# A change to a kernel

A Trainium2 kernel in raw Bass. Each change is traced through the code before it is run; then its result is given, and at the end why.

## The inputs

From the reference program:

~~~python
kernel_name = 'mk_gnn_preln_d4_gnn_r32_960b0e'
~~~

The reference program's inputs, by name, type and shape:

~~~text
x: float32 [3125, 64]
src: int32 [50000]
dst: int32 [50000]
edge_attr_32: float32 [50000, 32]
edge_type_16: int32 [50000]
edge_type_8: int32 [50000]
L0_gnn_weight: float32 [16, 64, 64]
L1_gnn_W_l: float32 [64, 64]
L1_gnn_b_l: float32 [64]
L1_gnn_W_r: float32 [64, 64]
L2_gnn_w1: float32 [160, 64]
L2_gnn_b1: float32 [64]
L2_gnn_w2: float32 [64, 64]
L2_gnn_b2: float32 [64]
L2_gnn_w3: float32 [128, 64]
L2_gnn_b3: float32 [64]
L2_gnn_w4: float32 [64, 64]
L2_gnn_b4: float32 [64]
L2_gnn_gamma: float32 [64]
L2_gnn_beta: float32 [64]
L3_gnn_rule_ids: int32 [4]
L3_gnn_W_r: float32 [8, 64, 64]
L3_gnn_Wq_w: float32 [64, 64]
L3_gnn_Wq_bias: float32 [64]
L3_gnn_Wk_w: float32 [192, 64]
L3_gnn_Wk_bias: float32 [64]
L3_gnn_rule_emb: float32 [32, 64]
L3_gnn_bias: float32 [64]
L3_gnn_ln_g: float32 [64]
L3_gnn_ln_b: float32 [64]
~~~

## The kernel

This version passes the check below. Parts that the changes do not touch are left out, as marked.

~~~python
import concourse.bass as bass
from concourse import mybir
from contextlib import ExitStack
P = 128
SG = 8
def network(nc, a, out, N, E):
    fp32, i32, bf16 = mybir.dt.float32, mybir.dt.int32, mybir.dt.bfloat16
    ALU, ACT = mybir.AluOpType, mybir.ActivationFunctionType
# ... lines 9 to 14 stand in the diff
    R3 = a["L3_gnn_W_r"].shape[0]
    NR = a["L3_gnn_rule_ids"].shape[0]
    TE = -(-E // P)
    TN = -(-N // P)
    SLOTS = -(-(TE + TN - 1) // (2 * SG)) * 2 * SG
    G = SLOTS // SG
    SC = -(-SLOTS // P)
    NT = TN + 1
    assert NT % 2 == 0 and SLOTS - (TE + TN - 1) <= 1 and G % 2 == 0
    M = NT // 2
    C = NT * D
    ELAST = E - (TE - 1) * P
    NLAST = N - (TN - 1) * P
    EPS = 1e-5
    ctx = ExitStack()
    with ctx:
        def sb(name, shape, dt=fp32):
            return ctx.enter_context(nc.sbuf_tensor(name, shape, dt))
# ... lines 33 to 42 left out
        table3_d = dram("table3", (NT * P, R3 * 2 * D))
        drel_d = dram("slot_node", (SLOTS, P), bf16)
        ea_slot_d = dram("edge_attr_by_slot", (SLOTS, P * ED))
        src_d = dram("tile_source", (SC * P, P))
        W = D + 1
        PIECES = (16, 16, 12, 8)
        FIRST = [sum(PIECES[:c]) for c in range(len(PIECES))]
        START = [SG * f for f in FIRST]
        ROWS_OF = [SG * n for n in PIECES]
        flat = sb("flat", [P, SLOTS * D])
        values = flat[:, 0:2 * P * W].rearrange("p (s d) -> p s d", d=W)
        taken = [0]
        def early(rows_, shape, dt=fp32):
            n = 1
            for k in shape:
# ... lines 58 to 64 stand in the diff
                return x
            names = "abcd"[:len(shape)]
            return x.rearrange(f"p ({' '.join(names)}) -> p {' '.join(names)}", **dict(zip(names, shape)))
        PLACES = 64
        got = early(P, [PLACES * W])
        ident = sb("ident", [P, P])
# ... lines 71 to 76 left out
        fill_i = early(1, [2 * P], i32)
        zero_i = early(1, [P], i32)
# ... lines 79 to 95 left out
        rule_ids = sb("rule_ids", [NR, 1], i32)
        rule_rows = sb("rule_rows", [NR, D])
        ruleT = sb("ruleT", [D, NR])
        key_rule = sb("key_rule", [P, NR])
        rel_sum = sb("rel_sum", [P, R3])
        rel_key = sb("rel_key", [P, R3, D])
        def row(name, t0=0, t1=NT):
            return rows[:, ROWS.index(name), :].unsqueeze(1).broadcast_to([P, t1 - t0, D])
        dst_rows = early(P, [SC, P], i32)
        reach_i = sb("reach_i", [P, SC], i32)
        reach = sb("reach", [P, SC])
        slot_t = sb("slot_t", [P, SC])
        slot_n = sb("slot_n", [P, SC])
# ... lines 109 to 121 stand in the diff
        xs = sb("xs", [P, NT, D])
        h = sb("h", [P, NT, D])
        uvT = sb("uvT", [P, 3 * C])
        u = uvT[:, 0:C].rearrange("p (t d) -> p t d", d=D)
        v = uvT[:, C:2 * C].rearrange("p (t d) -> p t d", d=D)
        hT = uvT[:, 2 * C:3 * C].rearrange("p (m k) -> p m k", k=P)
# ... lines 128 to 133 left out
        qn_room = sb("qn", [P, (NT - 1) * (D + NR) + P])
        qn = qn_room[:, 0:NT * (D + NR)].rearrange("p (t c) -> p t c", c=D + NR)
        h_parts = uvT[:, 0:3 * C // 2].bitcast(bf16).rearrange("p (a t d) -> p a t d", a=3, d=D)
        h_rest = uvT[:, 3 * C // 2:5 * C // 2].rearrange("p (t d) -> p t d", d=D)
        RING = 4
        TG = -(-TE // SG)
# ... lines 140 to 149 stand in the diff
        ea_room = early(P, [2 * SG * ED])
        ea = ea_room.rearrange("p (b k) -> p b k", b=2)
        tile_idx1 = ea_room[:, 0:TE].bitcast(i32)
# ... lines 153 to 159 stand in the diff
        base = sb("base", [P, SC * P])
        rule_e = sb("rule_e", [P, P, NR])
        pack = early(P, [SC, 4, P], i32)
        dprev = early(P, [SC, P], i32)
        dnext = early(P, [SC, P], i32)
        work = [early(P, [SC, P]) for _ in range(3)]
        drel_rows = early(P, [SC, P // 2]).bitcast(bf16)
        ps = ctx.enter_context(nc.psum_tensor("ps", [P, 4096], fp32))
        acc = ps[:, 0:2048]
        aux = ps[:, 2048:4096]
# ... lines 170 to 180 left out
        PICK, CH = 3, 5
        BINS, BIN = 2 * TN // CH, CH * PICK * P // 2
        assert TN % CH == 0 and src_oh_at + BINS * BIN <= taken[0] and 2 * PICK * P <= M * P
        src_oh = flat[:, src_oh_at:src_oh_at + BINS * BIN].bitcast(bf16).rearrange("p (q t k) -> p q t k", q=BINS, t=CH)
        src_row = uT.rearrange("p m k -> p (m k)")[:, 0:2 * PICK * P].rearrange("p (b k) -> p b k", b=2)
        top, fore, back = [sb(name, [P, P]) for name in ("top", "fore", "back")]
        carry_f = sb("carry_f", [1, P + 1])
        carry_b = sb("carry_b", [1, P + 1])
        carry_col = sb("carry_col", [P, 2])
        drop = sb("drop", [1, 1])
# ... lines 191 to 199 stand in the diff
        bqk = early(P, [NR])
        b23 = early(P, [D])
        mean_col = early(P, [1])
        pre = early(P, [NT, D])
        pre2 = early(P, [NT, D])
        src_rows = early(P, [SC, P])
        HALVES = ((0, 16), (16, NT))
        assert 8 < M <= 16 and M * P + 2 * NR * M <= 2048
        def pair(name):
            return paired[:, PAIRS.index(name), :]
        def part(x, t0, t1):
            return x[:, t0:t1, :]
        PITCH, SHIFT = 73, 3
# ... lines 213 to 218 stand in the diff
        assert KEPT + WIDE - W + ROWS_OF[LAST] * WIDE <= 2 * P * W
        padded = flat[:, KEPT + WIDE - W:KEPT + WIDE - W + ROWS_OF[LAST] * WIDE]
        padded_rows = padded.rearrange("p (s d) -> p s d", d=WIDE)
        def room_of(n):
            return SHIFT + PITCH * n - ASIDE * (n % 7 == 6)
        assert ASIDE <= WIDE - W and all(room_of(n) // 512 == (room_of(n) + WIDE - 1) // 512 for n in range(NT))
        qr_ps = [ps[:, 2048 + 1024 * k:2048 + 1024 * (k + 1)].rearrange("p (q s c) -> p q s c", q=2, s=4) for k in range(2)]
        assert QR <= P
# ... lines 227 to 229 left out
        def tiles(x):
            return x[:, 0:C].rearrange("p (t d) -> p t d", t=NT)
        S = {}
        def s(name):
            if name not in S:
                S[name] = sem(name)
            return S[name]
        for name in ("init", "const", "scratch", "x_in", "weights", "dst_in", "dve"):
            s(name)
        gat = [s(f"gathered{b}") for b in range(RING)]
        tile_gat = [s(f"tiles_gathered{b}") for b in range(TRING)]
# ... lines 241 to 245 left out
        NB = G // RING
        assert G % RING == 0
        def loaded(engine, row_, largest):
            _, values_ = nc.values_load_multi_w_load_instructions(
                row_, engines=[engine], min_val=0, max_val=largest,
                skip_runtime_bounds_check_because="counted on the chip from the destinations")
            return values_
        def slot_tiles(engine, g):
# ... lines 254 to 259 stand in the diff
        def picks_of(k):
# ... lines 261 to 268 stand in the diff
            for g in range(G):
                step(g, g % RING, G - g)
        def landed(eng, l, g, b):
            eng.wait_ge(gat[b], ((l - 2) * NB + 1) * PER + (g - b) * (PER // RING))
        BIG, FAR = 1e38, 2.0 ** 20
        def chunk(eng, c, step):
            for lg in range(PIECES[c]):
                step(FIRST[c] + lg, lg, lg % RING, PIECES[c] - lg)
        def summed(c, lg, left):
# ... lines 278 to 281 left out
            if c == 2:
                once = PIECES[c] - RING
# ... lines 284 to 313 left out
        for j, name in enumerate(ROWS):
# ... lines 315 to 319 left out
        def _(sp):
            full = (TE - 1) * P
            sp.dma_start(xs[:, 0:TN - 1, :], a["x"][0:(TN - 1) * P, :].rearrange("(t p) d -> p t d", p=P)).then_inc(s("x_in"), 16)
            sp.wait_ge(s("xs_clear"), 1)
            sp.dma_start(xs[0:NLAST, TN - 1, :], a["x"][(TN - 1) * P:N, :]).then_inc(s("x_in"), 16)
            sp.dma_start(dst_rows[:, 0:SC - 1, :], a["dst"][0:(SC - 1) * P * P].rearrange("(c p k) -> p c k", p=P, k=P)).then_inc(s("dst_in"), 16)
# ... lines 326 to 332 stand in the diff
                sp.dma_start(tile_pack[TE - 1 - (SC - 1) * P:TE - (SC - 1) * P, j, SC - 1, 0:ELAST], a[name][full:E].unsqueeze(0)).then_inc(s("tiles_in"), 16)
            dflat = dst_d.rearrange("t k -> (t k)")
            sp.dma_start(dflat[1:E + 1].rearrange("(p k) -> p k", k=E // 16), a["dst"].rearrange("(p k) -> p k", k=E // 16)).then_inc(s("scratch"), 16)
            for j, name in enumerate(("src", "dst", "edge_type_16", "edge_type_8")):
                sp.dma_start(pack_d[0:TE - 1, j * P:(j + 1) * P], a[name][0:full].rearrange("(t k) -> t k", k=P)).then_inc(s("scratch"), 16)
                sp.dma_start(pack_d[TE - 1:TE, j * P:j * P + ELAST], a[name][full:E].unsqueeze(0)).then_inc(s("scratch"), 16)
            for j, f in enumerate((zero_i, fill_i, zero_i, zero_i)):
                sp.dma_start(pack_d[TE - 1:TE, j * P + ELAST:(j + 1) * P], f[0:1, 0:P - ELAST]).then_inc(s("scratch"), 16)
            for q in range(2):
                sp.dma_start(w0[q * D:(q + 1) * D], a["L0_gnn_weight"].rearrange("r i o -> i r o")).then_inc(s("w0_in"), 16)
            def table_out(l, n, b, table):
                sp.wait_ge(s("tabA"), NT * l + n + 1)
                sp.wait_ge(s("tabB"), NT * l + n + 1)
                sp.dma_start(table[bass.ds(n * P, P), :], stage[:, b, :]).then_inc(tab[b], 16)
# ... lines 347 to 354 left out
            sp.dma_start(ea_d[E:TE * P, :].rearrange("n d -> (n d)").unsqueeze(0), zeros[0:1, :].unsqueeze(1).broadcast_to([1, (TE * P - E) * ED // 512, 512])).then_inc(s("ea_scratch"), 16)
            sp.wait_ge(s("work"), 1)
            for c in range(SC):
                sp.dma_start(drel_d[START[c]:START[c] + ROWS_OF[c], :], drel_rows[0:ROWS_OF[c], c, :]).then_inc(s("drel_out"), 16)
            sp.wait_ge(s("tile_work"), 1)
# ... lines 360 to 362 left out
            for c in range(SC):
                sp.wait_ge(s("ea_taken"), 16 * (c + 1))
                sp.dma_start(ea_slot_d[START[c]:START[c] + ROWS_OF[c], :], ea_rows[0:ROWS_OF[c], :]).then_inc(s("ea_slot_out"), 16)
            def plain_table(src_, table, signal, count):
                for k, (t0, t1) in enumerate(HALVES):
                    sp.wait_ge(s(signal), count + k)
                    sp.dma_start(table[t0 * P:t1 * P, :].rearrange("(t p) d -> p t d", p=P), part(src_, t0, t1)).then_inc(s("plain_table_out"), 16)
# ... lines 370 to 376 left out
            for q in range(2, PICKS):
                sp.wait_ge(s("src_oh"), TN // CH * (q - 1))
# ... lines 379 to 383 left out
            def drow_in(k, g, b):
                sp.wait_ge(s("ohT"), k * G + g + 1)
# ... lines 386 to 397 left out
            sp.dma_start(out[HALVES[1][0] * P:(TN - 1) * P, :].rearrange("(t p) d -> p t d", p=P), xs[:, HALVES[1][0]:TN - 1, :]).then_inc(s("stored"), 16)
            sp.dma_start(out[(TN - 1) * P:N, :], xs[0:NLAST, TN - 1, :]).then_inc(s("stored"), 16)
            sp.wait_ge(s("stored"), 48)
        @block.gpsimd
        def _(pool):
            nc.gpsimd.iota(iota_n[:], pattern=[[1, P]], base=0, channel_multiplier=0, allow_small_or_imprecise_dtypes=True).then_inc(s("const"), 1)
            nc.gpsimd.iota(iota_tile[:], pattern=[[P, SC]], base=0, channel_multiplier=1, allow_small_or_imprecise_dtypes=True).then_inc(s("const"), 1)
            for c in range(SC):
                nc.gpsimd.iota(iota_slot[:, c:c + 1], pattern=[[1, 1]], base=START[c], channel_multiplier=1, allow_small_or_imprecise_dtypes=True).then_inc(s("const"), 1)
            nc.gpsimd.iota(iota_p[:], pattern=[[1, 1]], base=0, channel_multiplier=1, allow_small_or_imprecise_dtypes=True).then_inc(s("const"), 1)
            nc.gpsimd.iota(iota_node[:], pattern=[[P, NT]], base=0, channel_multiplier=1, allow_small_or_imprecise_dtypes=True).then_inc(s("const"), 1)
            nc.gpsimd.memset(ident[:], 0.0).then_inc(s("ident0"), 1)
# ... lines 410 to 415 left out
            pool.dma_start(dflat[E + 1:(TE + 1) * P].unsqueeze(0), fill_i[0:1, 0:(TE + 1) * P - E - 1]).then_inc(s("scratch_fill"), 16)
# ... lines 417 to 420 left out
            for c in range(SC):
                n = min(P, SLOTS - START[c])
                at_ = bass.IndirectOffsetOnAxis(ap=slot_ti[0:n, c:c + 1], axis=0)
                nc.gpsimd.indirect_dma_start(pack[0:n, c, :, :].rearrange("p a k -> p (a k)"), None, pack_d[:, :], at_).then_inc(s("packed"), 16)
                nc.gpsimd.indirect_dma_start(dprev[0:n, c, :], None, dst_d[:, :], at_).then_inc(s("packed"), 16)
                nc.gpsimd.indirect_dma_start(dnext[0:n, c, :], None, dst_d[:, :], at_, element_offset=2).then_inc(s("packed"), 16)
            def gather(l, g, table, dest, idx):
                b = g % RING
                for j in range(SG):
                    at_ = bass.IndirectOffsetOnAxis(ap=idx[:, g * SG + j:g * SG + j + 1], axis=0)
                    nc.gpsimd.indirect_dma_start(dest[:, b, j, :], None, table, at_).then_inc(gat[b], 16)
            pool.wait_ge(s("tables_made"), 1)
# ... lines 433 to 439 stand in the diff
                if g >= TRING:
                    pool.wait_ge(s("used"), g - TRING + 3 + 3)
                gather_tiles(0, g, table0_d.rearrange("n (r d) -> (n r) d", d=D), lambda p: got0[:, p, 0:D], tile_idx0)
                if g in TAKE_EA:
# ... lines 444 to 447 left out
                    nc.gpsimd.indirect_dma_start(ea_rows[0:ROWS_OF[c], :], None, ea_d.rearrange("(t e) d -> t (e d)", e=P),
                                                 bass.IndirectOffsetOnAxis(ap=slot_ti[0:ROWS_OF[c], c:c + 1], axis=0)).then_inc(s("ea_taken"), 16)
            pool.wait_ge(s("weights"), NW)
            nc.gpsimd.indirect_dma_start(rule_rows[:], None, a["L3_gnn_rule_emb"][:, :],
                                         bass.IndirectOffsetOnAxis(ap=rule_ids[:, 0:1], axis=0)).then_inc(s("rule_rows"), 16)
            pool.wait_ge(s("plain_table_out"), 32)
            for g in range(TG):
                if g >= TRING:
                    pool.wait_ge(s("used"), G + g - TRING + 3 + 3)
                gather_tiles(1, g, table1_d[:, :], lambda p: got0[:, p, 0:D], tile_idx1)
            pool.wait_ge(s("plain_table_out"), 64)
            for g in range(G):
                if g >= RING:
                    pool.wait_ge(s("used"), 2 * G + g - RING + 3)
# ... lines 462 to 474 stand in the diff
            chain = [0]
            def link(ins):
                chain[0] += 1
                ins.then_inc(s("dve"), 1)
                dve.wait_ge(s("dve"), chain[0])
            V.memset(xs[:, TN - 1:NT, :], 0.0).then_inc(s("xs_clear"), 1)
# ... lines 481 to 485 left out
            V.memset(tile_pack[:, :, SC - 1, :], 0).then_inc(s("init"), 1)
            def stage_free(eng, l, n):
                before = l * len(range(n % 4, NT, 4)) + n // 4
                if before:
                    eng.wait_ge(tab[n % 4], 16 * before)
# ... lines 491 to 499 left out
            def deviation(between=None):
# ... lines 501 to 504 left out
                V.tensor_scalar(var[:], var[:], 1.0 / D, EPS, ALU.mult, ALU.add).then_inc(s("var"), 1)
# ... lines 506 to 512 left out
            def rectified():
                deviation()
                for t0, t1 in HALVES:
                    V.scalar_tensor_tensor(part(h, t0, t1), part(v, t0, t1), 0.0, each(std, t0, t1), ALU.max, ALU.mult).then_inc(s("h"), 1)
# ... lines 517 to 526 left out
            link(V.memset(pack[:, SC - 1, :, :], 0))
            dve.sem_inc(s("pack_clear"), 1)
            dve.wait_ge(s("reach_row"), 1)
            for c in range(SC):
                link(V.tensor_scalar(work[0][:, :, :].rearrange("p c k -> p (c k)"), aux[:, 1024:1024 + SC * P], iota_slot[:, c:c + 1], None, ALU.is_lt, ALU.add, accum_out=slot_t[:, c:c + 1]))
            link(V.tensor_copy(slot_ti[:], slot_t[:]))
            link(V.tensor_scalar(reach_i[:], slot_ti[:], PLACES - 1, None, ALU.bitwise_and))
            link(V.tensor_scalar(slot_place[:], reach_i[:], float(W), None, ALU.mult))
            link(V.tensor_tensor(slot_n[:], iota_slot[:], slot_t[:], ALU.subtract))
            V.tensor_scalar(slot_n128[:], slot_n[:], float(P), None, ALU.mult).then_inc(s("slot_t"), 1)
            for n in range(EARLY):
                table_half(n)
# ... lines 539 to 546 stand in the diff
            V.memset(zeros[:], 0.0).then_inc(s("init_w"), 1)
            V.memset(w1c[:], 0.0).then_inc(s("init_w"), 1)
            V.memset(paired, 0.0).then_inc(s("init_w"), 1)
            V.memset(wqk, 0.0).then_inc(s("init_w"), 1)
# ... lines 551 to 559 stand in the diff
            link(V.tensor_scalar(valid[:], work[2], 0.0, None, ALU.is_ge))
            link(V.tensor_scalar(seg_start[:], work[2], float(P - 1), None, ALU.is_le))
            link(V.tensor_tensor(valid[:], valid[:], seg_start[:], ALU.mult))
            for seg, other in ((seg_start, dprev), (seg_end, dnext)):
                link(V.tensor_tensor(seg[:], dst_, other, ALU.not_equal))
                link(V.tensor_tensor(seg[:], seg[:], valid[:], ALU.mult))
# ... lines 566 to 572 stand in the diff
            dve.sem_inc(s("tables_made"), 1)
            def segment_bounds():
                link(V.tensor_scalar(valid[:], valid[:], 2.0 * BIG, -BIG, ALU.mult, ALU.add))
                link(V.tensor_scalar(seg_start[:], seg_start[:], -BIG, None, ALU.mult))
                link(V.tensor_scalar(seg_end[:], seg_end[:], -BIG, None, ALU.mult))
                for c in range(SC):
                    V.tensor_tensor_scan(open_s[:, c, :], zeros[:, 0:P], seg_start[:, c, :], 0.0, ALU.add, ALU.min)
                    link(V.tensor_tensor_scan(open_e[:, c, ::-1], zeros[:, 0:P], seg_end[:, c, ::-1], 0.0, ALU.add, ALU.min))
                link(V.tensor_scalar(aside[:, 0:1], slot_n[:, LAST:SC], 6.0, float(ASIDE), ALU.is_equal, ALU.mult))
                for n in range(13, NT, 7):
                    link(V.tensor_scalar(drop_b[:], slot_n[:, LAST:SC], float(n), float(ASIDE), ALU.is_equal, ALU.mult))
                    link(V.tensor_tensor(aside[:, 0:1], aside[:, 0:1], drop_b[:], ALU.add))
# ... lines 585 to 590 stand in the diff
                link(V.tensor_copy(row_open[:].rearrange("o e c k -> o (e c k)"), aux[0:1, 0:2 * SC * P]))
# ... lines 592 to 597 stand in the diff
                for c in range(1, SC):
                    link(V.tensor_scalar(held[:, 0, c - 1, :], iota_node[:], low_b[:, 0, c:c + 1], carried[:, c:c + 1], ALU.is_equal, ALU.mult))
                link(V.tensor_scalar(held[:, 1], held[:, 0], -1.0, 1.0, ALU.mult, ALU.add))
                link(V.memset(carry_f[:], -BIG))
                link(V.memset(carry_b[:], -BIG))
            def onehots(g, b):
                for j in range(SG):
                    last = V.tensor_scalar(oh[:, b, j, :], iota_n[:], drel[:, bass.ds(g * SG + j, 1)], None, ALU.is_equal)
                last.then_inc(s("oh"), 1)
            def onehots_T(k, g, b):
                dve.wait_ge(drows[b], (k * G // 2 + 1) * 16 + (g - b) * 8)
                V.tensor_scalar(ohT[:, b], drow[:, b], iota_p[:, 0:1], None, ALU.is_equal).then_inc(s("ohT"), 1)
            def first_layer():
                for g in range(G):
                    dve.wait_ge(s("used"), g + 1)
                    onehots(g, g % 2)
            def sources(q, b):
                dve.wait_ge(srcs[b], 8 * (q - b) + 16)
                for c in range(TN // CH):
                    dve.wait_ge(s("src_used"), TN // CH * q + c + 1)
                    for k in range(CH):
                        last = V.tensor_scalar(src_oh[:, 5 * b + c, k, :], src_row[:, b], iota_node[:, CH * c + k:CH * c + k + 1], None, ALU.is_equal)
                    last.then_inc(s("src_oh"), 1)
            def picked(q, b):
                dve.wait_ge(s("src_used"), TN // CH * (q + 3))
                first = ((q + 1) * 2 * SG + 2 * SG - PICK) % PLACES
                V.tensor_reduce(got0[:, first:first + PICK, 0:D], picked_ps[b].rearrange("p k a d -> p k d a"), AX, ALU.add).then_inc(s("picked"), 1)
            def mean_layer():
                for i in range(G // 2):
# ... lines 627 to 629 left out
                    dve.wait_ge(s("used"), G + 2 * i + 1)
# ... lines 631 to 633 left out
                    dve.wait_ge(s("used"), G + 2 * i + 2)
# ... lines 635 to 640 left out
            dve.wait_ge(s("used"), 2 + G)
# ... lines 642 to 696 left out
            V.tensor_tensor(h_parts[:, 2], h_rest, h_parts[:, 1], ALU.subtract).then_inc(s("qn"), 1)
# ... lines 698 to 703 left out
            dve.wait_ge(s("used"), 2 + 2 * G)
            for t0, t1 in HALVES:
                V.tensor_tensor(part(u, t0, t1), part(tiles(acc), t0, t1), each(rcnt, t0, t1), ALU.mult).then_inc(s("u"), 1)
# ... lines 707 to 730 left out
            def before2(g, b):
                dve.wait_ge(s("eb_ps"), g + 1)
                onehots_T(0, g, b)
                dve.wait_ge(s("used"), 2 * G + g + 1)
# ... lines 735 to 744 left out
            dve.wait_ge(s("used"), 2 + 3 * G)
# ... lines 746 to 759 left out
            for n in range(NT):
                dve.wait_ge(s("node_mm"), 17 + (n >= HALVES[1][0]))
                stage_free(dve, 1, n)
                V.tensor_tensor(stage[:, n % 4, :].rearrange("p (r q d) -> p r q d", q=2, d=D)[:, :, 1, :],
                                aux[:, n * D:(n + 1) * D].unsqueeze(1).broadcast_to([P, R3, D]), rel_key[:], ALU.add).then_inc(s("tabA"), 1)
            for k, (t0, t1) in enumerate(HALVES):
                dve.wait_ge(s("node_mm"), 19 + k)
                V.tensor_tensor(qn[:, t0:t1, 0:D], part(tiles(aux), t0, t1), row("L3_gnn_Wq_bias", t0, t1), ALU.add).then_inc(s("qn"), 1)
            V.tensor_tensor(qn[:, :, D:QR], aux[:, M * P:M * P + NT * NR].rearrange("p (t r) -> p t r", r=NR),
                            bqk.unsqueeze(1).broadcast_to([P, NT, NR]), ALU.add).then_inc(s("qn"), 1)
            def before3(g, b):
# ... lines 771 to 782 stand in the diff
                dve.wait_ge(s("used"), 3 * G + w + 1)
                for j in range(SG):
                    last = V.tensor_scalar(oh[:, b % 2, j, :], iota_n[:], drel[:, bass.ds(w * SG + j, 1)], base[:, bass.ds(w * SG + j, 1)], ALU.is_equal, ALU.mult)
                last.then_inc(s("oh"), 1)
            def last_weights_of(k):
                w = FIRST[LAST] + k
                dve.wait_ge(s("used"), 3 * G + (w + 1 if k < 2 else FIRST[LAST] + 2 if k < 4 else w - 1))
                for j in range(SG):
                    last = V.tensor_scalar((oh, ohT)[k % 4 // 2][:, k % 2, j, :], iota_n[:], drel[:, bass.ds(w * SG + j, 1)], base[:, bass.ds(w * SG + j, 1)], ALU.is_equal, ALU.mult)
                last.then_inc(s("oh"), 1)
# ... lines 793 to 800 left out
            def mix(c):
# ... lines 802 to 826 left out
                V.tensor_scalar(prob[:, 0:n, :], prob[:, 0:n, :], 0.0, None, ALU.min).then_inc(s("exp_in"), 1)
# ... lines 828 to 831 left out
                if c:
# ... lines 833 to 835 left out
                    dve.wait_ge(s("used"), 2 + 3 * G + FIRST[c])
# ... lines 837 to 840 left out
            dve.sem_inc(s("scored"), 2)
            dve.sem_inc(s("prod"), 2)
# ... lines 843 to 848 left out
            dve.wait_ge(s("used"), 2 + 4 * G)
# ... lines 850 to 860 left out
        def _(act):
            A = nc.scalar
            roots, moved, squares = [0], [0], [0]
            def root():
                for t0, t1 in HALVES:
                    squares[0] += 1
                    act.wait_ge(s("centred"), squares[0])
                    A.activation(part(u, t0, t1), part(v, t0, t1), ACT.Square).then_inc(s("squared"), 1)
                roots[0] += 1
                act.wait_ge(s("var"), roots[0])
                A.activation(std[:], var[:], ACT.Sqrt).then_inc(s("std"), 1)
            def take_transposed(dest):
                for m in range(0, M, 4):
                    n = min(4, M - m)
                    act.wait_ge(s("T_ps"), moved[0] + 1)
                    A.copy(dest[:, m:m + n, :], tp[moved[0] % 2][:, 0:n * P].rearrange("p (m k) -> p m k", m=n)).then_inc(s("T_sb"), 1)
# ... lines 877 to 883 left out
            for n in range(NT):
# ... lines 885 to 888 left out
                if n >= EARLY:
                    act.wait_ge(s("tab_ps"), 2 * n + 1)
                    A.copy(stage[:, n % 4, 0:512], acc[:, at_:at_ + 512]).then_inc(s("tabA"), 1)
                act.wait_ge(s("tab_ps"), 2 * n + 2)
                A.copy(stage[:, n % 4, 512:1024], acc[:, at_ + 512:at_ + 1024]).then_inc(s("tabB"), 1)
# ... lines 894 to 896 left out
            for k, (t0, t1) in enumerate(HALVES):
                act.wait_ge(s("elu_in"), 1 + k)
                A.activation(part(v, t0, t1), part(v, t0, t1), ACT.Exp).then_inc(s("elu_exp"), 1)
            root()
            take_transposed(hT)
            def take_ea(g, b):
                act.wait_ge(s("eaT_ps"), g + 3)
                act.wait_ge(s("eb_ps"), g + 1)
                A.copy(eaT[:, b % 2], tp[b % 2][:, 0:2 * P].rearrange("p (q k) -> p q k", q=2)).then_inc(s("eaT_sb"), 1)
            def step2(g, b, left):
# ... lines 907 to 909 left out
                act.wait_ge(s("used"), 2 * G + g + 1)
                A.activation(msg[:, b % 2], got1[:, b], ACT.Silu).then_inc(s("silu"), 1)
# ... lines 912 to 914 left out
            act.wait_ge(s("used"), 2 + 3 * G)
            t0, t1 = HALVES[1]
            A.copy(part(u, t0, t1), part(tiles(acc), t0, t1)).then_inc(s("u_second"), 1)
            take_transposed(uT)
            for k, (t0, t1) in enumerate(HALVES):
                act.wait_ge(s("silu_in"), 1 + k)
                A.activation(part(u, t0, t1), part(v, t0, t1), ACT.Silu).then_inc(s("silu_out"), 1)
# ... lines 922 to 925 left out
            for n in range(NT):
                act.wait_ge(s("tab_ps"), 2 * NT + n + 1)
                stage_free(1, n)
                A.copy(stage[:, n % 4, :].rearrange("p (r q d) -> p r q d", q=2, d=D)[:, :, 0, :],
# ... lines 930 to 943 stand in the diff
                if c == LAST:
                    act.wait_ge(s("used"), 2 + 3 * G + FIRST[LAST - 1])
                    A.copy(flat[:, KEPT:KEPT + WIDE - W], zeros[:, 0:WIDE - W])
                    for lg in range(PIECES[LAST]):
                        A.copy(padded_rows[:, lg * SG:(lg + 1) * SG, W:WIDE], zeros[:, 0:SG * (WIDE - W)].rearrange("p (s d) -> p s d", s=SG))
                    A.activation(padded_rows[:, :, D:W], zeros[:, 0:ROWS_OF[LAST]].unsqueeze(2), ACT.Copy, bias=1.0).then_inc(s("padding"), 1)
                chunk(act, c, step3(c))
                act.wait_ge(s("exp_in"), c + 1)
                if c:
                    A.activation(drop[:], drop[:], ACT.Exp, scale=float(D) ** -0.5).then_inc(s("drop"), 1)
                A.activation(prob[:, 0:n, :], prob[:, 0:n, :], ACT.Exp, scale=float(D) ** -0.5).then_inc(s("exp_out"), 1)
            root()
        @block.tensor
        def _(pe):
            T = nc.tensor
# ... lines 959 to 963 left out
            pe.sem_inc(s("qr_ps"), 2)
            pe.sem_inc(s("src_used"), 2 * TN // CH)
            pe.wait_ge(s("const"), 9)
            pe.wait_ge(s("reach"), 1)
            for c in range(SC):
                last = T.matmul(aux[:, 1024 + c * P:1024 + (c + 1) * P], reach[:, c:c + 1].broadcast_to([P, P]), ident[:], start=True, stop=True)
            last.then_inc(s("reach_row"), 1)
            def node_transposes(src, *ready):
                for m in range(0, M, 4):
# ... lines 973 to 976 left out
                    for j in range(m, min(M, m + 4)):
                        last = T.transpose(tp[moved[0] % 2][:, (j - m) * P:(j - m + 1) * P], part(src, 2 * j, 2 * j + 2).rearrange("p t d -> p (t d)"), ident[:])
                    last.then_inc(s("T_ps"), 1)
                    moved[0] += 1
            def node_products(dest, lhs, w, more=None):
                for k, (t0, t1) in enumerate(HALVES):
                    pe.wait_ge(s("T_sb"), moved[0] - (2, 0)[k])
                    for m in range(t0 // 2, t1 // 2):
                        last = T.matmul(dest[:, m * P:(m + 1) * P], lhs[:, m, :], w, start=True, stop=True)
                        if more is not None:
                            last = T.matmul(dest[:, M * P + 2 * NR * m:M * P + 2 * NR * (m + 1)], lhs[:, m, :], more, start=True, stop=True)
                    last.then_inc(s("node_mm"), 1)
# ... lines 989 to 1006 left out
            def sum_into_nodes(b, n, rows_):
                for j in range(SG):
                    last = T.matmul(acc[:, bass.ds(n[j] * D, D)], oh[:, b, j, :], rows_[:, j, :], start=False, stop=True, skip_group_check=True)
                last.then_inc(s("used"), 1)
            def pick(q, b):
                pe.wait_ge(s("picked"), q + 1)
                for c in range(TN // CH):
                    pe.wait_ge(s("src_oh"), TN // CH * q + c + 1)
                    for k in range(CH):
                        t = CH * c + k
                        for j in range(PICK):
                            last = T.matmul(picked_ps[b][:, j], src_oh[:, 5 * b + c, k, j * P:(j + 1) * P], h_parts[:, :, t, :],
                                            start=(t == 0 and j % 2 == 0), stop=(t == TN - 1), skip_group_check=True)
                    last.then_inc(s("src_used"), 1)
            def gathered_sums(l):
                pitch, shift, width = ((PITCH, SHIFT, W), (D, 0, D))[l]
                def step(g, b, left):
# ... lines 1024 to 1026 left out
                    place = slot_places(PE_, g)
                    pe.wait_ge(s("oh"), l * G + g + 1)
# ... lines 1029 to 1032 left out
                    for j in range(SG):
                        last = T.matmul(acc[:, bass.ds(n[j] * pitch + shift, width)], oh[:, b % 2, j, :], got[:, bass.ds(place[j], width)],
                                        start=False, stop=True, skip_group_check=True)
                    last.then_inc(s("used"), 1)
# ... lines 1037 to 1043 left out
            for c in range(SC):
                T.transpose(aux[0:1, START[c]:START[c] + P], slot_n[:, c:c + 1], ident[:])
                last = T.transpose(aux[0:1, 512 + START[c]:512 + START[c] + P], slot_place[:, c:c + 1], ident[:])
            last.then_inc(s("rows_ps"), 1)
            for n in range(EARLY, LATE):
                table_ps(0, n)
            def rows_to_columns(j, rows_, first):
                for c in range(SC):
                    last = T.transpose(aux[:, 512 * j + first[c]:512 * j + first[c] + P], rows_[:, c, :], ident[:])
# ... lines 1053 to 1063 stand in the diff
            pe.wait_ge(s("tabB"), NT)
            pe.wait_ge(s("tables_made"), 1)
            rows_to_columns(0, work[0], START)
            clear_sums()
            pe.wait_ge(s("bounds"), 1)
# ... lines 1069 to 1074 stand in the diff
            pe.wait_ge(s("bounds"), 2)
            T.matmul(aux[:, 1536:1536 + 2 * SC], low_T[:].broadcast_to([2 * SC, P]), ident[0:2 * SC, 0:2 * SC], start=True, stop=True).then_inc(s("bounds_ps"), 1)
            gathered_sums(0)
            node_transposes(h[:], *both("h", 3))
# ... lines 1079 to 1081 left out
            for q, rows_ in enumerate((wl_rows, wr_rows)):
                T.transpose(aux[:, q * D:(q + 1) * D], rows_[:].rearrange("o q i -> o (q i)"), ident[0:D, 0:D])
            T.transpose(aux[0:D, 128:128 + P], w2, ident[:])
            T.transpose(aux[:, 256:256 + P], pair("wq"), ident[:])
            pe.wait_ge(s("rule_rows"), 16)
            T.matmul(aux[0:D, 1024:1024 + NR], rule_rows[:], ident[0:NR, 0:NR], start=True, stop=True)
            pe.wait_ge(s("rel_sum"), 1)
            for r in range(R3):
                last = T.matmul(aux[:, 512 + r * D:512 + (r + 1) * D], rel_sum[0:D, r:r + 1].broadcast_to([D, P]), wk2[:], start=True, stop=True)
            last.then_inc(s("prep_ps"), 1)
# ... lines 1092 to 1094 left out
            T.matmul(aux[:, 1664:1664 + NR], wk3[:].rearrange("p q d -> p (q d)"), ruleT[:], start=True, stop=True).then_inc(s("prep_ps"), 1)
            pe.wait_ge(s("prep"), 2)
            T.matmul(aux[:, 1024:1024 + NR], wqT, key_rule[:], start=True, stop=True)
            T.matmul(aux[:, 1024 + NR:1024 + 2 * NR], bq_col.broadcast_to([D, P]), key_rule[0:D, :], start=True, stop=True).then_inc(s("prep_ps"), 1)
            pe.wait_ge(s("prep"), 3)
            node_products(aux, hT, pair("wr"))
            pe.wait_ge(s("qn"), 1)
# ... lines 1102 to 1114 left out
            def ea_T(g, b):
                pe.wait_ge(eas[b % 2], 16 + (g - b % 2) * 8)
                for q in range(2):
                    last = T.transpose(tp[b % 2][:, q * P:(q + 1) * P], ea[:, b % 2, q * P:(q + 1) * P], ident[:])
                last.then_inc(s("eaT_ps"), 1)
            def edges2(g, b, n):
                pe.wait_ge(s("ohT"), g + 3)
                pe.wait_ge(s("eaT_sb"), g + 1)
                for q in range(2):
                    T.matmul(eb[b % 2][:, 256 * q:256 * q + 256], eaT[:, b % 2, q, :], w1c.rearrange("p s d -> p (s d)"), start=True, stop=False, skip_group_check=True)
                    for j in range(4 * q, 4 * q + 4):
                        last = T.matmul(eb[b % 2][:, j * D:(j + 1) * D], ohT[:, b % 2, j, :], v[:, bass.ds(n[j], 1), :].rearrange("p t d -> p (t d)"), start=False, stop=True, skip_group_check=True)
                last.then_inc(s("eb_ps"), 1)
            tiles_of = {0: slot_tiles(PE_, 0)}
            def step2(g, b, left):
# ... lines 1130 to 1138 left out
                pe.wait_ge(s("oh"), 2 * G + g + 1)
# ... lines 1140 to 1157 left out
            pe.wait_ge(s("qn"), 4)
            def query(g, b, n):
                pe.wait_ge(s("ohT"), G + g + 3)
                pe.wait_ge(s("prod"), g + 1)
                for j in range(SG):
                    last = T.matmul(qr_ps[g % 2][:, j // 4, j % 4], ohT[:, b % 2, j, :], qn_room[:, bass.ds(n[j] * QR, P)], start=True, stop=True)
                last.then_inc(s("qr_ps"), 1)
            def weigh(w, lw, b, n=None):
                n = n or slot_tiles(PE_, w)
                pe.wait_ge(s("oh"), 3 * G + w + 1)
                pe.wait_ge(s("values"), w + 1)
                for j in range(SG):
                    last = T.matmul(acc[:, bass.ds(n[j] * PITCH + SHIFT, W)], oh[:, b % 2, j, :], values[:, bass.ds(lw * SG + j, 1), :].rearrange("p s d -> p (s d)"),
                                    start=False, stop=True, skip_group_check=True)
                last.then_inc(s("used"), 1)
# ... lines 1173 to 1180 left out
            def mix(c):
                n = ROWS_OF[c]
                pe.wait_ge(s("scored"), 2 + FIRST[c] + PIECES[c])
                T.transpose(room[0][0:n, 0:P], base[:, START[c]:START[c] + n], ident[:]).then_inc(s("sm_ps"), 1)
                pe.wait_ge(s("sm"), 3 * c + 1)
                T.transpose(room[1][0:1, 0:n], fore[0:n, P - 1:P], ident[0:n, 0:n])
                T.transpose(room[2][0:1, 0:n], back[0:n, 0:1], ident[0:n, 0:n]).then_inc(s("sm_ps"), 1)
                pe.wait_ge(s("sm"), 3 * c + 2)
                T.matmul(room[3][0:n, 0:1], carry_f[0:1, 0:n], ident[0:1, 0:1], start=True, stop=True)
                T.matmul(room[3][0:n, 1:2], carry_b[0:1, 1:n + 1], ident[0:1, 0:1], start=True, stop=True).then_inc(s("sm_ps"), 1)
                pe.wait_ge(s("sm"), 3 * c + 3)
                T.transpose(room[0][:, 0:n], top[0:n, :], ident[0:n, 0:n]).then_inc(s("sm_ps"), 1)
                if c:
                    pe.wait_ge(s("drop"), c)
                    T.matmul(room[1][:, 0:1], drop[:].broadcast_to([1, P]), ident[0:1, 0:1], start=True, stop=True).then_inc(s("drop_ps"), 1)
# ... lines 1196 to 1201 left out
            for k in range(PIECES[LAST]):
# ... lines 1203 to 1205 left out
                pe.wait_ge(s("oh"), 3 * G + w + 1)
                pe.wait_ge(s("values"), w + 1)
                for j in range(SG):
                    last = T.matmul(acc[:, bass.ds(at_[j], WIDE)], (oh, ohT)[k % 4 // 2][:, k % 2, j, :],
                                    flat[:, bass.ds(from_left[j] + (KEPT + WIDE - W - ASIDE + (k * SG + j) * WIDE), WIDE)],
                                    start=False, stop=True, skip_group_check=True)
                last.then_inc(s("used"), 1)
# ... lines 1213 to 1216 left out
def kernel(**inputs):
# ... lines 1218 to 1223 left out
    N, E = arrays["x"].shape[0], arrays["src"].shape[0]
# ... lines 1225 to 1227 left out
~~~

## The check

Each version is built for the chip and then run in the instruction-level simulator with its race detector on. The run must end, and the outputs must be finite and agree with the reference within bounds. A version can fail by a data race, a semaphore race, a deadlock, NaN or inf, wrong values, a read of memory that it has not written, or a refusal by the build. The simulator fills memory that was never written with NaN and refuses most reads of bytes that still belong to an earlier tile.

## Change 1, to the kernel above

~~~diff
--- before.py
+++ after.py
@@ -9,6 +9,7 @@
     AX = mybir.AxisListType.X
     PE_ = mybir.EngineType.PE
     SP_ = mybir.EngineType.SP
+    DVE_, ACT_ = mybir.EngineType.DVE, mybir.EngineType.Activation
     D = a["x"].shape[1]
     ED = a["edge_attr_32"].shape[1]
     R0 = a["L0_gnn_weight"].shape[0]
@@ -58,7 +59,7 @@
                 n *= k
             x = flat[0:rows_, taken[0]:taken[0] + n]
             taken[0] += n
-            assert taken[0] <= SLOTS * (D - 2)
+            assert taken[0] <= SLOTS * (D - 3)
             if dt != fp32:
                 x = x.bitcast(dt)
             if len(shape) == 1:
@@ -109,13 +110,13 @@
         slot_n128 = sb("slot_n128", [P, SC])
         slot_ti = sb("slot_ti", [P, SC], i32)
         slot_place = sb("slot_place", [P, SC])
-        slot_row = flat[0:1, SLOTS * (D - 2):SLOTS * D].bitcast(i32).rearrange("o (g k j) -> o g k j", k=2, j=SG)
+        slot_row = flat[0:1, SLOTS * (D - 3):SLOTS * D].bitcast(i32).rearrange("o (g k j) -> o g k j", k=3, j=SG)
         slot_aside = sb("slot_aside", [1, 2, PIECES[-1], SG], i32)
         aside = sb("aside", [P, 2])
         drel = sb("drel", [P, SLOTS])
         tile_idx0 = early(P, [TE], i32)
         idx1 = early(P, [SLOTS], i32)
-        idx3 = sb("idx3", [P, SLOTS], i32)
+        tile_idx3 = sb("tile_idx3", [P, TE], i32)
         seg_start = sb("seg_start", [P, SC, P])
         seg_end = sb("seg_end", [P, SC, P])
         valid = sb("valid", [P, SC, P])
@@ -140,10 +141,9 @@
         TRING = PLACES // SG
         got0 = got.rearrange("p (t d) -> p t d", d=W)
         got1 = got[:, 0:RING * SG * D].rearrange("p (b s d) -> p b s d", b=RING, s=SG)
-        assert TRING * SG >= TN + 4 * SG and PLACES * W >= 4 * SC * P and TE <= SC * P
-        tile_pack = got[:, 0:2 * SC * P].bitcast(i32).rearrange("p (a c k) -> p a c k", a=2, c=SC)
-        tile_work = got[:, 2 * SC * P:4 * SC * P].rearrange("p (a c k) -> p a c k", a=2, c=SC)
-        got3 = uvT[:, 0:RING * SG * 2 * D].rearrange("p (b s d) -> p b s d", b=RING, s=SG)
+        assert TRING * SG >= TN + 4 * SG and PLACES * W >= 6 * SC * P and TE <= SC * P
+        tile_pack = got[:, 0:3 * SC * P].bitcast(i32).rearrange("p (a c k) -> p a c k", a=3, c=SC)
+        tile_work = got[:, 3 * SC * P:6 * SC * P].rearrange("p (a c k) -> p a c k", a=3, c=SC)
         oh = sb("oh", [P, 2, SG, P])
         drow = sb("drow", [P, 2, SG, P], bf16)
         ohT = sb("ohT", [P, 2, SG, P])
@@ -153,7 +153,6 @@
         src_oh_at = taken[0]
         eaT = early(P, [2, 2, P])
         msg = sb("msg", [P, 2, SG, D])
-        prod = msg[:, 0].rearrange("p (q s) d -> p q s d", q=2)
         stage = early(P, [4, R0 * D])
         ea_rows = stage.rearrange("p b k -> p (b k)")
         assert P * ED == 4 * R0 * D
@@ -191,9 +190,10 @@
         drop_b = sb("drop_b", [P, 1])
         rescale = sb("rescale", [P, NT])
         den = sb("den", [P, NT])
-        prob = flat[:, 2 * P * W:2 * P * W + P * NR].rearrange("p (s r) -> p s r", r=NR)
-        prob_m = flat[:, 2 * P * W + P * NR:2 * P * W + 2 * P * NR].rearrange("p (s r) -> p s r", r=NR)
-        assert 2 * P * W + 2 * P * NR <= SLOTS * (D - 2)
+        prob = uvT[:, 0:P * NR].rearrange("p (s r) -> p s r", r=NR)
+        prob_m = uvT[:, P * NR:2 * P * NR].rearrange("p (s r) -> p s r", r=NR)
+        RING3 = 2 * P * W
+        assert RING3 + PLACES * 2 * D <= SLOTS * (D - 3) and 2 * P * NR <= C
         PAIRS = ("wk1", "w1a", "w1b", "w3a", "wq", "wl", "wr", "w23", "w4", "centre")
         paired = early(P, [len(PAIRS), P])
         wqk = early(P, [2 * NR])
@@ -213,6 +213,7 @@
         assert all((SHIFT + PITCH * n) // 512 == (SHIFT + PITCH * n + W - 1) // 512 for n in range(NT)) and SHIFT + PITCH * NT <= 2048
         mixed = acc[:, SHIFT:SHIFT + PITCH * NT].rearrange("p (t d) -> p t d", d=PITCH)
         QR = D + NR
+        AT3 = 1536 + 4 * SC
         WIDE, ASIDE = 127, 56
         LAST = SC - 1
         KEPT = (PIECES[LAST - 1] * SG) * W
@@ -254,6 +255,8 @@
             return loaded(engine, slot_row[0:1, g, 0, :], NT - 1)
         def slot_places(engine, g):
             return loaded(engine, slot_row[0:1, g, 1, :], (PLACES - 1) * W)
+        def slot_places3(engine, g):
+            return loaded(engine, slot_row[0:1, g, 2, :], (PLACES - 1) * 2 * D)
         def tiles_in(k):
             return min(SG, TE - k * SG)
         PICKS = 22
@@ -261,8 +264,10 @@
             return PICK if k % 2 and 1 <= k // 2 <= PICKS else 0
         def tiles_landed(eng, l, k):
             b = k % TRING
-            of_layer = sum(tiles_in(q) for q in range(b, TG, TRING))
-            eng.wait_ge(tile_gat[b], 16 * (l * of_layer + sum(tiles_in(q) - l * picks_of(q) for q in range(b, k + 1, TRING))))
+            def gathered_in(n, q):
+                return tiles_in(q) - (picks_of(q) if n == 1 else 0)
+            of_layers = sum(gathered_in(n, q) for n in range(l) for q in range(b, TG, TRING))
+            eng.wait_ge(tile_gat[b], 16 * (of_layers + sum(gathered_in(l, q) for q in range(b, k + 1, TRING))))
         EARLY = 6
         TAKE_EA = (12, 22, 32, 42)
         def groups(eng, step):
@@ -326,7 +331,7 @@
             sp.wait_ge(s("init"), INIT)
             sp.dma_start(dst_rows[0:TE - 1 - (SC - 1) * P, SC - 1, :],
                          a["dst"][(SC - 1) * P * P:full].rearrange("(p k) -> p k", k=P)).then_inc(s("dst_in"), 16)
-            for j, name in enumerate(("src", "edge_type_16")):
+            for j, name in enumerate(("src", "edge_type_16", "edge_type_8")):
                 sp.dma_start(tile_pack[:, j, 0:SC - 1, :], a[name][0:(SC - 1) * P * P].rearrange("(c p k) -> p c k", p=P, k=P)).then_inc(s("tiles_in"), 16)
                 sp.dma_start(tile_pack[0:TE - 1 - (SC - 1) * P, j, SC - 1, :],
                              a[name][(SC - 1) * P * P:full].rearrange("(p k) -> p k", k=P)).then_inc(s("tiles_in"), 16)
@@ -433,7 +438,7 @@
             for b in range(4):
                 pool.wait_ge(tab[b], 16 * len(range(b, NT, 4)))
             def gather_tiles(l, k, table, dest, idx):
-                for t in range(k * SG, k * SG + tiles_in(k) - l * picks_of(k)):
+                for t in range(k * SG, k * SG + tiles_in(k) - (picks_of(k) if l == 1 else 0)):
                     at_ = bass.IndirectOffsetOnAxis(ap=idx[:, t:t + 1], axis=0)
                     nc.gpsimd.indirect_dma_start(dest(t % PLACES), None, table, at_).then_inc(tile_gat[k % TRING], 16)
             for g in range(TG):
@@ -462,13 +467,15 @@
                 gather(2, g, table2_d[:, :], got1, idx1)
             for b in range(4):
                 pool.wait_ge(tab[b], 32 * len(range(b, NT, 4)))
-            for g in range(G):
-                if g == RING - 1:
+            got3 = flat[:, RING3:RING3 + PLACES * 2 * D].rearrange("p (t d) -> p t d", d=2 * D)
+            for k in range(TG):
+                if k == 3:
                     pool.wait_ge(s("node_mm"), 20)
-                if g >= RING:
-                    pool.wait_ge(s("scored"), g - RING + 3)
-                    pool.wait_ge(s("values"), g - RING + 1)
-                gather(3, g, table3_d.rearrange("n (r d) -> (n r) d", d=2 * D), got3, idx3)
+                    pool.wait_ge(s("qn"), 4)
+                if k >= TRING:
+                    pool.wait_ge(s("scored"), k - TRING + 3 + 3)
+                    pool.wait_ge(s("values"), k - TRING + 3 + 1)
+                gather_tiles(2, k, table3_d.rearrange("n (r d) -> (n r) d", d=2 * D), lambda p: got3[:, p, :], tile_idx3)
         @block.vector
         def _(dve):
             V = nc.vector
@@ -539,8 +546,9 @@
             dve.wait_ge(s("rows_ps"), 1)
             for k in range(2):
                 V.tensor_copy(slot_row[:, :, k, :], aux[0:1, 512 * k:512 * k + SLOTS].rearrange("o (g j) -> o g j", j=SG)).then_inc(s("n_row"), 1)
-            dve.wait_ge(s("tiles_in"), 16 * 6)
+            dve.wait_ge(s("tiles_in"), 16 * 9)
             link(V.scalar_tensor_tensor(tile_work[:, 0], tile_pack[:, 0], float(R0), tile_pack[:, 1], ALU.mult, ALU.add))
+            link(V.scalar_tensor_tensor(tile_work[:, 2], tile_pack[:, 0], float(R3), tile_pack[:, 2], ALU.mult, ALU.add))
             link(V.tensor_copy(src_rows, tile_pack[:, 0]))
             V.tensor_copy(tile_work[:, 1], tile_pack[:, 0]).then_inc(s("tile_work"), 1)
             V.memset(qn_room[:, NT * QR:], 0.0)
@@ -551,9 +559,8 @@
             V.memset(base[:, SLOTS:], 0.0)
             dve.wait_ge(s("packed"), 16 * 3 * SC)
             dve.wait_ge(s("slot_t"), 1)
-            src_, dst_, _, t8 = (pack[:, :, j, :] for j in range(4))
+            src_, dst_ = (pack[:, :, j, :] for j in range(2))
             link(V.tensor_copy(work[0], src_))
-            link(V.scalar_tensor_tensor(work[1], src_, float(R3), t8, ALU.mult, ALU.add))
             for c in range(SC):
                 link(V.tensor_scalar(work[2][:, c, :], dst_[:, c, :], slot_n128[:, c:c + 1], None, ALU.subtract))
             V.tensor_copy(drel_rows, work[2]).then_inc(s("work"), 1)
@@ -566,7 +573,7 @@
             for e, seg in enumerate((valid, seg_start)):
                 link(V.scalar_tensor_tensor(masked, seg[:], -FAR, dst_, ALU.mult, ALU.add))
                 link(V.tensor_reduce(lows[:, e * SC:(e + 1) * SC], masked, AX, ALU.min))
-            for j, (t, n) in enumerate(((tile_idx0, TE), (tile_idx1, TE), (drel[:], SLOTS), (idx3[:], SLOTS))):
+            for j, (t, n) in enumerate(((tile_idx0, TE), (tile_idx1, TE), (tile_idx3[:], TE), (drel[:], SLOTS))):
                 dve.wait_ge(s("work_T"), j + 1)
                 link(V.tensor_copy(t, aux[:, 512 * j:512 * j + n]))
             link(V.memset(got0[:, :, D:W], 1.0))
@@ -585,6 +592,7 @@
                 link(V.tensor_scalar(aside[:, 1:2], slot_n[:, LAST:SC], float(PITCH), float(SHIFT), ALU.mult, ALU.add))
                 link(V.tensor_tensor(aside[:, 1:2], aside[:, 1:2], aside[:, 0:1], ALU.subtract))
                 link(V.tensor_scalar(aside[:, 0:1], aside[:, 0:1], -1.0, float(ASIDE), ALU.mult, ALU.add))
+                link(V.tensor_scalar(slot_place[:], reach_i[:], float(2 * D), None, ALU.mult))
                 dve.sem_inc(s("bounds"), 1)
                 dve.wait_ge(s("bounds_ps"), 1)
                 V.tensor_reduce(low_T[:], aux[0:2 * SC, 1024:1024 + P], AX, ALU.min).then_inc(s("bounds"), 1)
@@ -592,6 +600,7 @@
                 for e in range(2):
                     link(V.tensor_copy(slot_aside[:, e], aux[0:1, 1280 + P * e:1280 + P * e + ROWS_OF[LAST]].rearrange("o (g j) -> o g j", j=SG)))
                 dve.wait_ge(s("bounds_ps"), 2)
+                link(V.tensor_copy(slot_row[:, :, 2, :], aux[0:1, AT3:AT3 + SLOTS].rearrange("o (g j) -> o g j", j=SG)))
                 link(V.tensor_copy(low_b[:].rearrange("p e c -> p (e c)"), aux[:, 1536:1536 + 2 * SC]))
                 link(V.tensor_tensor(carried[:], low_b[:, 0], low_b[:, 1], ALU.is_lt))
                 link(V.tensor_scalar(low_b[:, 0], low_b[:, 0], FAR, None, ALU.add))
@@ -771,12 +780,16 @@
                 dve.wait_ge(s("qr_ps"), g + 1)
                 onehots_T(1, g, b)
             def score(g, lg, b):
-                landed(dve, 3, g, b)
+                place = slot_places3(DVE_, g)
+                if g < TG:
+                    tiles_landed(dve, 2, g)
                 dve.wait_ge(s("scored"), g + 2)
                 dve.wait_ge(s("qr_ps"), g + 3)
                 both_halves = "p (q s) d -> p q s d"
                 V.tensor_copy(rule_e[:, lg * SG:(lg + 1) * SG, :].rearrange(both_halves, q=2), qr_ps[g % 2][:, :, :, D:QR])
-                V.tensor_tensor(prod, qr_ps[g % 2][:, :, :, 0:D], got3[:, b, :, D:2 * D].rearrange(both_halves, q=2), ALU.mult).then_inc(s("prod"), 1)
+                for j in range(SG):
+                    last = V.tensor_tensor(msg[:, 0, j, :], qr_ps[g % 2][:, j // 4, j % 4, 0:D], flat[:, bass.ds(place[j] + (RING3 + D), D)], ALU.mult)
+                last.then_inc(s("prod"), 1)
                 dve.wait_ge(s("prod"), g + 3)
                 V.tensor_reduce(base[:, g * SG:(g + 1) * SG], msg[:, 0], AX, ALU.add).then_inc(s("scored"), 1)
             def weights_of(w, b):
@@ -930,14 +943,18 @@
                        acc[:, (n % 4) * 512:(n % 4) * 512 + 512].rearrange("p (r d) -> p r d", d=D)).then_inc(s("tabB"), 1)
             def step3(c):
                 def step(g, lg, b, left):
-                    landed(act, 3, g, b)
+                    place = slot_places3(ACT_, g)
+                    if g < TG:
+                        tiles_landed(act, 2, g)
                     if c == 2:
                         act.wait_ge(s("used"), 3 * G + g - 2 * PIECES[0] + 3)
                     if c == LAST:
                         to = padded_rows[:, lg * SG:(lg + 1) * SG, 0:D]
                     else:
                         to = values[:, START[c] % (2 * P) + lg * SG:START[c] % (2 * P) + (lg + 1) * SG, 0:D]
-                    A.copy(to, got3[:, b, :, 0:D]).then_inc(s("values"), 1)
+                    for j in range(SG):
+                        last = A.copy(to[:, j, :], flat[:, bass.ds(place[j] + RING3, D)])
+                    last.then_inc(s("values"), 1)
                 return step
             for c in range(SC):
                 n = ROWS_OF[c]
@@ -1053,11 +1070,10 @@
                 last.then_inc(s("work_T"), 1)
             pe.wait_ge(s("n_row"), 2)
             pe.wait_ge(s("tile_work"), 1)
-            for j in range(2):
+            for j in range(3):
                 rows_to_columns(j, tile_work[:, j], [c * P for c in range(SC)])
             pe.wait_ge(s("work"), 1)
-            for j, rows_ in ((2, work[2]), (3, work[1])):
-                rows_to_columns(j, rows_, START)
+            rows_to_columns(3, work[2], START)
             for n in range(LATE, NT):
                 table_ps(0, n)
             pe.wait_ge(s("tabA"), NT)
@@ -1069,6 +1085,8 @@
             for e, (t, k) in enumerate(((open_s, P - 1), (open_e, 0))):
                 for c in range(SC):
                     T.transpose(aux[0:1, (e * SC + c) * P:(e * SC + c + 1) * P], t[:, c, k:k + 1], ident[:])
+            for c in range(SC):
+                T.transpose(aux[0:1, AT3 + START[c]:AT3 + START[c] + P], slot_place[:, c:c + 1], ident[:])
             for e in range(2):
                 T.transpose(aux[0:1, 1280 + P * e:1280 + P * (e + 1)], aside[:, e:e + 1], ident[:])
             T.transpose(aux[0:2 * SC, 1024:1024 + P], lows[:], ident[:]).then_inc(s("bounds_ps"), 1)
~~~

### Trace

1. The diff in order.
   - Engine names DVE_ and ACT_ are added. The `early` cap drops to SLOTS*(D-3), and `slot_row` gains a third plane.
   - `idx3` becomes `tile_idx3` [P, TE]. `tile_pack` and `tile_work` hold three planes each.
   - `got3` moves from `uvT` to `flat` at RING3 as 64 places. `prob` and `prob_m` move to `uvT`. `prod` is replaced by slices of `msg`.
   - `AT3` and `slot_places3` are new, and `tiles_landed` gets a per-layer sum.
   - SP loads a third array, and the pool gathers layer 3 by tile.
   - DVE builds the third tile index and third place row. `score` and `step3` use register offsets. PE changes the transposes and adds slot_place ones.

2. Sizes. PIECES sum to 52, so G=52, SLOTS=416, SC=4, FIRST=0,16,32,44 and START=0,128,256,352. `stage` viewed as (r q d) against R0*D with P*ED=4*R0*D fits D=64, W=65, ED=32, R0=16, R3=8. TN%5==0, an even NT and 73*NT+3<=2048 with M>8 give TN=25, NT=26, M=13, C=1664. TE is 391 or 392, so TG=49.

3. Do the new asserts hold? PLACES*W = 4160 >= 6*512 = 3072. RING3 = 16640, plus 64*128 = 24832, is <= 416*61 = 25376. `2*P*NR <= C` needs NR <= 6. The older assert M*P+2*NR*M<=2048 allows up to 14, and NR is 4 by the input `L3_gnn_rule_ids: int32 [4]`. `taken[0] <= 25376` depends on omitted allocations. The second cannot be decided from here, so it remains a risk of refusal.

4. Tile index path. Three DMAs for each of three names give 9, matching `16 * 9`. The memset `tile_pack[:, :, SC - 1, :]` covers the new plane. Plane 2 is src*R3+type8, linked. `tile_work` 1536:3072 is disjoint from `tile_pack` 0:1536. PE writes j=0,1,2 from tile_work and 3 from work[2]. DVE reads tile_idx0, tile_idx1, tile_idx3, drel at 512*j, so the order agrees. `work_T` still gets four increments before the fifth. The later memset of got0 follows work_T 4, after the tile_work transposes.

5. Does aux 1024:1536, now written earlier, meet the reach row's reader? DVE reads it for `slot_t`, before its n_row copies. PE waits `n_row` 2 first, and that orders the pair.

6. Place row. `slot_place` is rewritten by reach_i*128. Its earlier transposes ended at rows_ps 1, which DVE already awaited. PE reads it behind `bounds` 1. AT3=1552. For c=3 the output is 1552+352=1904 to 2032, inside 2048 and in the single bank 1536:2048. The low_b matmul writes 1536:1544, which misses it. Its start flag clears bits, not data, as the Trainium skill's PSUM page says, so the transposed values stay. c=2 writes offsets 256:384 and c=3 overwrites from 352. The matmuls are on TensorE, in program order. DVE reads after bounds_ps 2, so nothing on PE writes the bank beside that read.

7. Is slot_row plane 2 visible to its readers? DVE's copy is linked, so its own register loads follow. ACT reaches step3 after many later DVE signals, such as `elu_in`. The maximum, 63*128=8064, fits the bound. The flat slice ends at 8064+16640+128=24832.

8. Gather counts. Layer 0 gathers all tiles, layer 1 subtracts the picks, and layer 2 gathers all. `gathered_in` says the same for each n. Layer 1 keeps its earlier value: full layer 0 plus tiles less picks. For layer 2, k=0 has the totals of both layers plus 8. The last group has 7 or 8 tiles on both sides.

9. Reuse of places. Tile group k-8 ends at tile 8(k-7)-1. A slot is its tile plus a node tile of at most 24, so its last slot is 8(k-7)+23, group k-5. Group g brings scored to g+3, since scored starts at 2. The wait `k - TRING + 3 + 3` is k-2, which is group k-5. Values for group k-5 reach k-4, and the wait is k-4. At k=8 these are scored 6 and values 4, which are groups 0..3. At k=48 they are 46 and 44, group 43. Both readers are covered.

10. Arrival. Slot group g reads tiles up to 8g+7, so group g of tiles is awaited. Groups 49 to 51 read tiles whose groups were all awaited earlier on the same engine. An increment from k+8 cannot fill the count for k, because it is issued only after group k+3 has been read. For a padding slot, the place holds a finite row.

11. Deadlock? score(g) needs tile group g, which needs values and scored of group g-5. Before, gather g needed g-4. The new dependency is looser, including at the chunk edges with `exp_in`.

12. The ring's bytes against earlier tenants of flat. Stage is covered by `tab[b]` 32*len. Weights and bqk are covered by node_mm 20 and qn 4, but only from k==3. The first three groups write 16640:19712 before that. Does `paired` or bqk lie there? From the end of the early list, src_rows 512, pre and pre2 3328, mean_col 1 and b23 64 come after bqk. If taken is near 25376, bqk sits near 21460 and paired starts near 20170, above 19712. Omitted allocations decide this. The printed lines show no overlap, but it is the thinnest place.

13. `prob` in u. DVE writes it in mix after qn needed node_mm 20, by which time the transposes of u are over. The old got3 overwrote u and v in the same phase, so they are dead. It does not overlap got3. The closing root writes u after the final `centred`.

14. score. Eight tensor_tensor ops write msg[:,0,j]. Each has one PSUM and one SBUF input, which is legal. `last` increments prod, and the reduce waits g+3. VectorE's queue is strict FIFO, so the last completion covers the earlier seven. Rewriting msg waits scored g+2, the previous reduce. ACT's eight copies end in one values increment on a FIFO engine, and weigh waits for it.

15. values writes begin behind tiles_landed(2, 0), which still implies all tab waits. From g=3 they also imply node_mm 20. The protection of flat 0:16640 is kept.

16. Forecast: no printed line yields a fault. The riskiest new access is the gather into flat at RING3 over old weights. It is closed by the pool's waits on `tab`, node_mm 20 and qn 4, provided the omitted layout agrees. A refusal by an assert is the next risk. A pass is expected.

Verdict before the run: it passes the check (chance of passing: 77 in 100).

### Result

The version passed the check.

## Why change 1 passed

A near version failed with a data race:

~~~text
PsumBankConflict: PSUM bank conflict (core 0): DVE READ(ps) and the earlier PE WRITE(ps) both use PSUM bank 7, partitions 0-31, and nothing orders them: the earlier instruction is PE instruction #117 and engine DVE is only synchronized with PE instructions through #116.
Prior Instruction I-18136 :  PE Matmult wait:S[bounds]>=2 out=[dt.float32@ps_set+3584:[[4096, 128], [1, 8]]] in=[dt.float32@ident_set:[[128, 8], [1, 8]], dt.float32@low_T_set:[[1, 8], [0, 128]]] start_tensor_calc=True stop_tensor_calc=True tile_size=(32, 128) tile_position=(0, 0)  update:S[bounds_ps]++1
[cut]
~~~

From that version to this one:

~~~diff
--- before.py
+++ after.py
@@ -600,6 +600,6 @@
                 for e in range(2):
                     link(V.tensor_copy(slot_aside[:, e], aux[0:1, 1280 + P * e:1280 + P * e + ROWS_OF[LAST]].rearrange("o (g j) -> o g j", j=SG)))
+                dve.wait_ge(s("bounds_ps"), 2)
                 link(V.tensor_copy(slot_row[:, :, 2, :], aux[0:1, AT3:AT3 + SLOTS].rearrange("o (g j) -> o g j", j=SG)))
-                dve.wait_ge(s("bounds_ps"), 2)
                 link(V.tensor_copy(low_b[:].rearrange("p e c -> p (e c)"), aux[:, 1536:1536 + 2 * SC]))
                 link(V.tensor_tensor(carried[:], low_b[:, 0], low_b[:, 1], ALU.is_lt))
~~~

The easiest break is the new read of PSUM bank 7. `AT3 = 1536 + 4 * SC` is 1552, so the place row lies in `aux[0:1, 1552:2032]`. The PE matmul `aux[:, 1536:1536 + 2 * SC]` writes columns 1536 to 1543 of the same bank on all 128 partitions. The columns are disjoint, but both the message and the Trainium skill's PSUM page judge by bank and 32-partition quadrant, reads included.

The transposed row is ready at `bounds_ps` 1. The matmul, however, waits only for `bounds` 2, which DVE raises with its `low_T` reduce before the place-row copy. In this version `dve.wait_ge(s("bounds_ps"), 2)` stands above the copy to `slot_row[:, :, 2, :]`, and that matmul itself carries the second increment, so its write has ended.

The near version has the same lines with the wait below the copy. Its message names the matmul with output `ps_set+3584` (2048 + 1536, bank 7), `wait:S[bounds]>=2` and `update:S[bounds_ps]++1`, as PE #117, with DVE synchronized only through #116. The DVE reader is cut from the message; it is likely the place-row copy, the only line that the fix moves relative to the wait. The matmul's start flag clears bits, not data, so the row survives.

The trace in hindsight. Step 6 decided it: "DVE reads after bounds_ps 2" names the exact wait whose lower position makes the near version fail. Its figures 1552, 1904 to 2032 and 1536:1544 recount correctly, as do the ring counts of steps 8 to 10.

Step 16 says of the ring "It is closed by the pool's waits on `tab`, node_mm 20 and qn 4". For k=0 to 2 only the `tab` waits have been made; the others stand under `if k == 3`. Those first 24 places, 16640:19712, rest on the omitted layout.

Step 12 guessed `taken` near 25376, and step 3 left `taken` open. The pass settles that the asserts hold and that the simulator found no overlap fault; the chip is not run. Step 7's `elu_in` producer is left out.

To carry over. When a new row is placed in a PSUM bank that another engine still writes at other columns in the same 32-partition quadrant, check that the reader waits for each such write that does not itself wait for the reader, not only for the instruction that produced the row.
